# A change to a kernel

A Trainium2 kernel in Tile for eight cores. Each change is traced through the code before it is run; then its result is given, and at the end why.

## The inputs

From the reference program:

~~~python
kernel_name = 'mk_xattn_ffn_d1_seqx_r4_0c28ee'
~~~

The reference program's inputs, by name, type and shape, before any split over the cores:

~~~text
x: bfloat16 [8, 256, 256]
ctx_1024: bfloat16 [8, 256, 256]
L0_xattn_Wq: bfloat16 [256, 256]
L0_xattn_bq: bfloat16 [256]
L0_xattn_Wk: bfloat16 [256, 256]
L0_xattn_bk: bfloat16 [256]
L0_xattn_Wv: bfloat16 [256, 256]
L0_xattn_bv: bfloat16 [256]
L0_xattn_Wo: bfloat16 [256, 256]
L0_xattn_bo: bfloat16 [256]
L0_ffn_Wr: bfloat16 [8, 256]
L0_ffn_W1: bfloat16 [8, 1024, 256]
L0_ffn_b1: bfloat16 [8, 1024]
L0_ffn_W2: bfloat16 [8, 256, 1024]
L0_ffn_b2: bfloat16 [8, 256]
~~~

## The kernel

This version passes the check below.

~~~python
from concourse import mybir
from concourse.masks import make_identity
BF = mybir.dt.bfloat16
F32 = mybir.dt.float32
I32 = mybir.dt.int32
U32 = mybir.dt.uint32
A = mybir.AluOpType
AF = mybir.ActivationFunctionType
AX = mybir.AxisListType
E = mybir.EngineType
SAFE2 = 16.0 * 60.0 * 60.0
ALL = ("core_a", "core_b", "hbm")
def input_shard_spec():
    return {"x": (ALL, None, None), "ctx_1024": (ALL, None, None)}
def kernel(tc, ins, outs):
    nc = tc.nc
    out = outs[0]
    x = ins["x"][0]
    ctx = ins["ctx_1024"][0]
    Wq, Wk, Wv, Wo = (ins[f"L0_xattn_W{c}"][:, :] for c in "qkvo")
    bq, bv, bo = (ins[f"L0_xattn_b{c}"] for c in "qvo")
    Wr = ins["L0_ffn_Wr"][:, :]
    W1, b1 = ins["L0_ffn_W1"], ins["L0_ffn_b1"]
    W2, b2 = ins["L0_ffn_W2"], ins["L0_ffn_b2"]
    V, S, G, T = nc.vector, nc.scalar, nc.gpsimd, nc.tensor
    with (
        tc.sbuf_pool(name="const", bufs=1) as cp,
        tc.sbuf_pool(name="work", bufs=2) as wp,
        tc.psum_pool(name="ps", bufs=1) as pp,
        tc.manual_schedule(engines={E.PE, E.Activation, E.DVE, E.Pool}),
    ):
        BUFS = {"t": 4, "m": 1, "o": 1, "h": 1, "y": 1}
        def ps(tag, shape, dt, name):
            return pp.tile(shape, dt, name=name, tag=tag, bufs=BUFS[tag])
        ctxT = cp.tile([128, 2, 256], BF, name="ctxT")
        WvT = cp.tile([128, 2, 256], BF, name="WvT")
        WoT = cp.tile([128, 2, 256], BF, name="WoT")
        W1T = [cp.tile([128, 2, 1024], BF, name=f"W1T{e}") for e in range(8)]
        W2T = [cp.tile([128, 8, 256], BF, name=f"W2T{e}") for e in range(8)]
        xin = [cp.tile([128, 256], BF, name=f"xin{t}") for t in range(2)]
        Wqn = cp.tile([128, 2, 256], BF, name="Wqn")
        Wkn = cp.tile([128, 2, 256], BF, name="Wkn")
        Wrn = cp.tile([8, 256], BF, name="Wrn")
        b1n = cp.tile([64, 128], BF, name="b1n")
        b2n = cp.tile([8, 256], BF, name="b2n")
        bvB = cp.tile([128, 256], BF, name="bvB")
        boB = cp.tile([128, 256], BF, name="boB")
        bpad = cp.tile([1, 16, 32], BF, name="bpad")
        bcol = cp.tile([128, 4], F32, name="bcol")
        ident = cp.tile([128, 128], BF, name="ident")
        r2 = "(t p) c -> p t c"
        S.dma_start(xin[0][:], x[0:128, :])
        S.dma_start(Wkn[:], Wk.rearrange(r2, p=128))
        S.dma_start(Wqn[:], Wq.rearrange(r2, p=128))
        S.dma_start(bvB[:], bv[:].partition_broadcast(128))
        S.dma_start(boB[:], bo[:].partition_broadcast(128))
        nc.sync.dma_start_transpose(ctxT[:], ctx)
        nc.sync.dma_start_transpose(WvT[:], Wv)
        nc.sync.dma_start_transpose(WoT[:], Wo)
        for e in range(8):
            nc.sync.dma_start_transpose(W1T[e][:], W1[e])
            nc.sync.dma_start_transpose(W2T[e][:], W2[e])
        wz = cp.tile([128, 512], BF, name="wz")
        V.memset(wz[:], 0.0)
        make_identity(nc, ident[:])
        V.memset(bpad[:, :, 16:32], 0.0)
        G.dma_start(bpad[:, :, 0:16], bq[:].rearrange("(o h d) -> o h d", o=1, d=16))
        iota_i = cp.tile([128, 8], I32, name="iota_i")
        G.iota(iota_i[:], pattern=[[1, 8]], base=0, channel_multiplier=0)
        G.dma_start(xin[1][:], x[128:256, :])
        G.dma_start(Wrn[:], Wr)
        G.dma_start(b1n[:], b1[:, :].rearrange("e (t m) -> (e t) m", m=128))
        mhalf = cp.tile([128, 1], F32, name="mhalf")
        V.memset(mhalf[:], -0.5)
        ones = cp.tile([1, 256], BF, name="ones")
        V.memset(ones[:], 1.0)
        WkP = cp.tile([128, 2, 16, 32], BF, name="WkP")
        V.memset(WkP[:, :, :, 16:32], 0.0)
        WqP = cp.tile([128, 2, 16, 32], BF, name="WqP")
        V.memset(WqP[:, :, :, 16:32], 0.0)
        Vaug = cp.tile([128, 2, 16, 17], BF, name="Vaug")
        V.memset(Vaug[:, :, :, 16:17], 1.0)
        colones = cp.tile([128, 1], BF, name="colones")
        V.memset(colones[:], 1.0)
        blk = cp.tile([128, 4], BF, name="blk")
        V.memset(blk[:], 0.0)
        for j in range(4):
            V.memset(blk[32 * j : 32 * j + 32, j : j + 1], 1.0)
        identF = cp.tile([128, 128], F32, name="identF")
        V.tensor_copy(identF[:], ident[:])
        krow = cp.tile([128, 1], F32, name="krow")
        V.tensor_reduce(krow[:], identF[:].rearrange("p (a b) -> p a b", b=32)[:, :, 16], axis=AX.X, op=A.add)
        iota8 = cp.tile([128, 8], F32, name="iota8")
        V.tensor_copy(iota8[:], iota_i[:])
        dz = wp.tile([128, 1], F32, name="dz")
        S.copy(dz[:], mhalf[:])
        wu = ps("h", [128, 512], F32, "wu")
        def warm_pe(n):
            for _ in range(n):
                T.matmul(wu[:], wz[:, 0:128], wz[:], start=True, stop=True)
        warm_pe(7)
        bps = ps("m", [128, 4], F32, "bps")
        for g in range(4):
            T.matmul(bps[:, g : g + 1], bpad[:, 4 * g : 4 * g + 4, :].rearrange("o a b -> o (a b)"), ones[:, 0:1], start=True, stop=True)
        def pad_tr(nat, c, tag):
            p = ps(tag, [128, 2, 128], BF, "pw")
            for o in range(2):
                T.transpose(p[:, o, :], nat[:, o, c * 128 : c * 128 + 128], ident[:])
            return p
        def pad_copy(p, dst, c, eng):
            v = p[:].rearrange("p o (h d) -> p (o h) d", d=16)
            (eng.copy if eng is S else eng.tensor_copy)(dst[:, c, :, 0:16], v)
        def wslice(w, c, g):
            return w[:, c, 4 * g : 4 * g + 4, :].rearrange("p a b -> p (a b)")
        def q_mm(o, t, g):
            for c in range(2):
                T.matmul(o, wslice(WqP, c, g), xnT[t][:, c, :], start=(c == 0), stop=(c == 1))
        def ln_tiles(nm):
            return [wp.tile([128, n], F32, name=f"{p}{nm}") for p, n in (("st", 6), ("mv", 2), ("ve", 1), ("rs", 1))]
        def ln_finish(st, mv, ve, rs):
            V.tensor_scalar(ve[:], mv[:, 1:2], 1e-5, None, op0=A.add)
            G.tensor_tensor(rs[:], ve[:], mhalf[:], op=A.pow)
            return mv, rs
        def ln_stats(src, nm):
            st, mv, ve, rs = ln_tiles(nm)
            V.bn_stats(st[:], src[:])
            V.bn_aggr(mv[:], st[:])
            return ln_finish(st, mv, ve, rs)
        def ln_apply(dst, src, mv, rs):
            V.tensor_scalar(dst[:], src[:], mv[:, 0:1], rs[:, 0:1], op0=A.subtract, op1=A.mult)
        KT = cp.tile([128, 4, 256], BF, name="KT")
        xnT = [cp.tile([128, 2, 128], BF, name=f"xnT{t}") for t in range(2)]
        QT = cp.tile([128, 4, 2, 128], BF, name="QT")
        xn = [cp.tile([128, 256], BF, name=f"xn{t}") for t in range(2)]
        KS = cp.tile([128, 4, 256], BF, name="KS")
        QS = [cp.tile([128, 4, 128], BF, name=f"QS{t}") for t in range(2)]
        def k_mm(gp):
            kp = ps("to"[gp], [128, 2, 256], F32, "kp")
            for i in range(2):
                for c in range(2):
                    T.matmul(kp[:, i, :], wslice(WkP, c, 2 * gp + i), ctxT[:, c, :], start=(c == 0), stop=(c == 1))
            return kp
        def x_tr(t):
            xp = ps("t", [128, 2, 128], BF, "xp")
            for c in range(2):
                T.transpose(xp[:, c, :], xn[t][:, c * 128 : c * 128 + 128], ident[:])
            return xp
        a0 = ln_stats(xin[0], "a0")
        l1 = ln_tiles("a1")
        V.bn_stats(l1[0][:], xin[1][:])
        pk = [pad_tr(Wkn, c, "t") for c in range(2)]
        pq = [pad_tr(Wqn, c, "ty"[c]) for c in range(2)]
        pad_copy(pk[0], WkP, 0, V)
        pad_copy(pk[1], WkP, 1, S)
        V.bn_aggr(l1[1][:], l1[0][:])
        V.tensor_copy(bcol[:], bps[:])
        ln_apply(xn[0], xin[0], *a0)
        a1 = ln_finish(*l1)
        pad_copy(pq[0], WqP, 0, V)
        pad_copy(pq[1], WqP, 1, V)
        xp0 = x_tr(0)
        V.tensor_copy(xnT[0][:], xp0[:])
        k0 = k_mm(0)
        S.activation(KT[:, 0:2, :], k0[:], AF.Identity, bias=krow[:, 0:1])
        def q_half(t, gp, tags="ym"):
            qp = ps(tags[gp], [128, 2, 128], F32, f"qp{gp}")
            for i in range(2):
                q_mm(qp[:, i, :], t, 2 * gp + i)
            V.tensor_tensor(
                QT[:, 2 * gp : 2 * gp + 2, t, :], qp[:], bcol[:, 2 * gp : 2 * gp + 2].unsqueeze(2).to_broadcast([128, 2, 128]), op=A.add
            )
        q_half(0, 0)
        G.tensor_tensor(KS[:, 0:2, :], KT[:, 0:2, :], KT[:, 0:2, :], op=A.mult)
        k1 = k_mm(1)
        q_half(0, 1)
        G.tensor_tensor(QS[0][:], QT[:, :, 0, :], QT[:, :, 0, :], op=A.mult)
        V.tensor_scalar(KT[:, 2:4, :], k1[:], krow[:, 0:1], None, op0=A.add)
        ln_apply(xn[1], xin[1], *a1)
        G.tensor_tensor(KS[:, 2:4, :], KT[:, 2:4, :], KT[:, 2:4, :], op=A.mult)
        PT = cp.tile([128, 16, 2, 2, 128], BF, name="PT")
        Ops = [None, None]
        def sts(t, *ns):
            for n in ns:
                g0, j = 2 * (n // 4), n % 4
                tp = ps("t", [128, 2, 2, 128], F32, "tp")
                r = slice(32 * j, 32 * j + 32)
                for i in range(2):
                    for k in range(2):
                        T.matmul(tp[:, i, k, :], KT[r, g0 + i, k * 128 : k * 128 + 128], QT[r, g0 + i, t, :], start=True, stop=True)
                h0 = 8 * (n // 4) + j
                S.activation(PT[:, h0 : h0 + 5 : 4, :, t, :], tp[:], AF.Exp, scale=0.25)
        def pv(t, *ns, o=None):
            for n in ns:
                h0 = 8 * (n // 4) + n % 4
                for h in (h0, h0 + 4):
                    for k in range(2):
                        T.matmul((o or Ops[t])[:, h, 0:17], PT[:, h, k, t, :], Vaug[:, k, h, :], start=(k == 0), stop=(k == 1))
        def true_max_softmax():
            negI = wp.tile([128, 128], BF, name="negI")
            V.tensor_scalar(negI[:], ident[:], -1.0, None, op0=A.mult)
            stg = wp.tile([128, 2, 4, 128], BF, name="stg")
            V.memset(stg[:], 0.0)
            KD = cp.tile([128, 4, 4, 256], BF, name="KD")
            V.memset(KD[:], 0.0)
            for j in range(4):
                V.tensor_copy(KD[32 * j : 32 * j + 32, :, j, :], KT[32 * j : 32 * j + 32, :, :])
            for t in range(2):
                for g in range(4):
                    for j in (0, 2):
                        sp = ps("t", [128, 2, 256], F32, "sp")
                        T.matmul(sp[:].rearrange("p a b -> p (a b)"), QT[:, g, t, :], KD[:, g, j : j + 2, :].rearrange("p a b -> p (a b)"), start=True, stop=True)
                        V.tensor_reduce(stg[:, t, g, 32 * j + 16 : 32 * j + 49 : 32], sp[:], axis=AX.X, op=A.max)
            qm = wp.tile([128, 4, 2, 128], BF, name="qm")
            for gp in range(2):
                mT = ps("y", [128, 2, 2, 128], F32, "mT")
                for i in range(2):
                    for t in range(2):
                        T.matmul(mT[:, i, t, :], stg[:, t, 2 * gp + i, :], negI[:], start=True, stop=True)
                V.tensor_tensor(qm[:, 2 * gp : 2 * gp + 2, :, :], mT[:], QT[:, 2 * gp : 2 * gp + 2, :, :], op=A.add)
            for h in range(16):
                g, r = h // 4, slice(32 * (h % 4), 32 * (h % 4) + 32)
                tp = ps("t", [128, 2, 256], F32, "tpm")
                for k in range(2):
                    T.matmul(
                        tp[:, k, :], KT[r, g, k * 128 : k * 128 + 128], qm[r, g, :, :].rearrange("p a b -> p (a b)"), start=True, stop=True
                    )
                S.activation(PT[:, h, :, :, :].rearrange("p k t q -> p k (t q)"), tp[:], AF.Exp, scale=0.25)
        WrT = cp.tile([128, 2, 8], BF, name="WrT")
        b1T = cp.tile([128, 64], F32, name="b1T")
        sts(0, 0, 1)
        sts(0, 2, 3)
        vps = [ps("my"[k], [128, 256], F32, "vp") for k in range(2)]
        for k in range(2):
            for c in range(2):
                T.matmul(vps[k][:], ctxT[:, c, k * 128 : k * 128 + 128], WvT[:, c, :], start=(c == 0), stop=(c == 1))
        xp1 = ps("o", [128, 2, 128], BF, "xp1")
        for c in range(2):
            T.transpose(xp1[:, c, :], xn[1][:, c * 128 : c * 128 + 128], ident[:])
        V.tensor_copy(xnT[1][:], xp1[:])
        for k in range(2):
            V.tensor_tensor(
                Vaug[:, k, :, 0:16], vps[k][:].rearrange("p (h d) -> p h d", d=16), bvB[:].rearrange("p (h d) -> p h d", d=16), op=A.add
            )
        xb = [cp.tile([128, 256], F32, name=f"xb{t}") for t in range(2)]
        for t in range(2):
            G.tensor_tensor(xb[t][:], xin[t][:], boB[:], op=A.add)
        sts(0, 4, 5)
        q_half(1, 0, "my")
        q_half(1, 1, "my")
        Ops[0] = ps("o", [128, 16, 32], F32, "Ops0")
        pv(0, 0, 1)
        sts(0, 6, 7)
        wrp = ps("y", [128, 80], BF, "wrp")
        for c in range(2):
            T.transpose(wrp[:, 8 * c : 8 * c + 8], Wrn[:, c * 128 : c * 128 + 128], ident[0:8, 0:8])
        T.transpose(wrp[:, 16:80], b1n[:], ident[0:64, 0:64])
        V.tensor_copy(WrT[:].rearrange("p a b -> p (a b)"), wrp[:, 0:16])
        V.tensor_copy(b1T[:], wrp[:, 16:80])
        V.tensor_tensor(QS[1][:], QT[:, :, 1, :], QT[:, :, 1, :], op=A.mult)
        warm_pe(1)
        pv(0, 2, 3)
        sts(1, 0, 1)
        nrm = ps("m", [128, 4, 4, 4], F32, "nrm")
        for i, (src, w) in enumerate(((KS, 0), (KS, 1), (QS[0], 0), (QS[1], 0))):
            for g in range(4):
                T.matmul(nrm[:, i, g, :], src[:, g, w * 128 : w * 128 + 128], blk[:], start=True, stop=True)
        nm = wp.tile([128, 2], BF, name="nm")
        V.tensor_reduce(nm[:], nrm[:].rearrange("p (a b) g j -> p a (b g j)", a=2), axis=AX.X, op=A.max)
        pv(0, 4, 5)
        sts(1, 2, 3)
        warm_pe(1)
        pv(0, 6, 7)
        G.dma_start(b2n[:], b2[:, :])
        x1 = [cp.tile([128, 256], F32, name=f"x1{t}") for t in range(2)]
        x2 = [cp.tile([128, 256], F32, name=f"x2{t}") for t in range(2)]
        x2T = [cp.tile([128, 2, 128], BF, name=f"x2T{t}") for t in range(2)]
        x2L = [cp.tile([128, 2, 128], BF, name=f"x2L{t}") for t in range(2)]
        wgt = [cp.tile([128, 8], F32, name=f"wgt{t}") for t in range(2)]
        acc = [cp.tile([128, 256], F32, name=f"acc{t}") for t in range(2)]
        OT = [cp.tile([128, 2, 128], BF, name=f"OT{t}") for t in range(2)]
        On = [cp.tile([128, 256], BF, name=f"On{t}") for t in range(2)]
        lb = [ln_tiles(f"b{t}") for t in range(2)]
        def tail_norm(t, o):
            rec = wp.tile([128, 16], F32, name="rec")
            V.reciprocal(rec[:], o[:, :, 16])
            V.tensor_tensor(
                On[t][:].rearrange("p (h d) -> p h d", d=16),
                o[:, :, 0:16],
                rec[:].unsqueeze(2).to_broadcast([128, 16, 16]),
                op=A.mult,
            )
        def tail_tr(t):
            op_ = ps("m", [128, 2, 128], BF, "op_")
            for c in range(2):
                T.transpose(op_[:, c, :], On[t][:, c * 128 : c * 128 + 128], ident[:])
            V.tensor_copy(OT[t][:], op_[:])
        def tail_wo(t):
            xo = ps("m", [128, 256], F32, "xo")
            for c in range(2):
                T.matmul(xo[:], OT[t][:, c, :], WoT[:, c, :], start=(c == 0), stop=(c == 1))
            V.tensor_tensor(x1[t][:], xo[:], xb[t][:], op=A.add)
            st, mv, ve, rs = lb[t]
            V.bn_stats(st[:], x1[t][:])
            V.bn_aggr(mv[:], st[:])
            ln_finish(st, mv, ve, rs)
        box = {}
        def tail_x2(t):
            xp = ps("m", [128, 2, 128], F32, "xp2")
            for c in range(2):
                T.transpose(xp[:, c, :], x2[t][:, c * 128 : c * 128 + 128], identF[:])
            V.tensor_copy(x2T[t][:], xp[:])
            box["xp", t] = xp
        def tail_lo(t):
            V.tensor_tensor(x2L[t][:], box["xp", t][:], x2T[t][:], op=A.subtract)
        def route_a(t):
            lg = ps("m", [128, 8], F32, "lg")
            for i, src in enumerate((x2T[t], x2L[t])):
                for c in range(2):
                    T.matmul(lg[:], src[:, c, :], WrT[:, c, :], start=(i + c == 0), stop=(i + c == 2))
            sc = wp.tile([128, 8], F32, name="sc")
            m8 = wp.tile([128, 8], F32, name="m8")
            i8 = wp.tile([128, 8], U32, name="i8")
            V.tensor_copy(sc[:], lg[:])
            V.max(m8[:], sc[:])
            V.max_index(i8[:], m8[:], sc[:])
            d = wp.tile([128, 1], F32, name="d")
            V.tensor_tensor(d[:], m8[:, 1:2], m8[:, 0:1], op=A.subtract)
            fi = wp.tile([128, 2], F32, name="fi")
            V.tensor_copy(fi[:], i8[:, 0:2])
            return d, fi
        def route_b(t, d, fi):
            th = wp.tile([128, 1], F32, name="th")
            S.activation(th[:], d[:], AF.Tanh, scale=0.5)
            w12 = wp.tile([128, 2], F32, name="w12")
            V.tensor_scalar(w12[:, 0:1], th[:], -0.5, 0.5, op0=A.mult, op1=A.add)
            V.tensor_scalar(w12[:, 1:2], th[:], 0.5, 0.5, op0=A.mult, op1=A.add)
            oh = wp.tile([128, 2, 8], F32, name="oh")
            for k in range(2):
                V.tensor_scalar(oh[:, k, :], iota8[:], fi[:, k : k + 1], w12[:, k : k + 1], op0=A.is_equal, op1=A.mult)
            V.tensor_tensor(wgt[t][:], oh[:, 0, :], oh[:, 1, :], op=A.add)
            wgb = wp.tile([128, 8], BF, name=f"wgb{t}")
            V.tensor_copy(wgb[:], wgt[t][:])
            return wgb
        def route_c(t, wgb):
            wTp = ps("m", [8, 128], BF, "wTp")
            T.transpose(wTp[:], wgb[:], ident[:])
            wT = wp.tile([8, 128], BF, name="wT")
            V.tensor_copy(wT[:], wTp[:])
            return wT
        def route_d(t, wT):
            b2p = ps("m", [128, 256], F32, "b2p")
            T.matmul(b2p[:], wT[:], b2n[:], start=True, stop=True)
            V.tensor_tensor(acc[t][:], b2p[:], x1[t][:], op=A.add)
        nt = ps("y", [1, 2, 128], F32, "nt")
        for i in range(2):
            T.matmul(nt[:, i, :], nm[:, i : i + 1], ident[:], start=True, stop=True)
        n2 = wp.tile([1, 2], F32, name="n2")
        V.tensor_reduce(n2[:], nt[:], axis=AX.X, op=A.max)
        bnd = wp.tile([1, 1], F32, name="bnd")
        G.tensor_tensor(bnd[:], n2[:, 0:1], n2[:, 1:2], op=A.mult)
        flag = wp.tile([1, 1], I32, name="flag")
        G.tensor_scalar(flag[:], bnd[:], SAFE2, None, op0=A.is_gt)
        tail_norm(0, Ops[0])
        sts(1, 4, 5)
        warm_pe(1)
        tail_tr(0)
        sts(1, 6, 7)
        tail_wo(0)
        ln_apply(x2[0], x1[0], lb[0][1], lb[0][3])
        unsafe = nc.values_load(
            flag[0:1, 0:1], engines=[E.PE, E.DVE, E.Activation, E.Pool], skip_runtime_bounds_check_because="a comparison writes 0 or 1"
        )
        with tc.If(unsafe != 0, preferred_fallthrough_block=True):
            true_max_softmax()
            o0 = ps("m", [128, 16, 32], F32, "Ofb")
            pv(0, *range(8), o=o0)
            tail_norm(0, o0)
            tail_tr(0)
            tail_wo(0)
            ln_apply(x2[0], x1[0], lb[0][1], lb[0][3])
        Ops[1] = ps("o", [128, 16, 32], F32, "Ops1")
        pv(1, 0, 1, 2, 3)
        tail_x2(0)
        pv(1, 4, 5, 6, 7)
        tail_norm(1, Ops[1])
        tail_lo(0)
        fin = [cp.tile([128, 256], BF, name=f"fin{t}") for t in range(2)]
        warm = wp.tile([128, 1], F32, name="warm")
        S.activation(warm[:], mhalf[:], AF.Gelu)
        def w1_half(t, e, hT, half):
            ph = ps("t", [128, 4, 128], F32, "ph")
            for i in range(4):
                m = 4 * half + i
                for c in range(2):
                    T.matmul(ph[:, i, :], W1T[e][:, c, m * 128 : m * 128 + 128], x2T[t][:, c, :], start=(c == 0), stop=(c == 1))
            if half == 0:
                for i in range(4):
                    S.activation(hT[:, i, :], ph[:, i, :], AF.Gelu, bias=b1T[:, e * 8 + i : e * 8 + i + 1])
            else:
                hb = wp.tile([128, 4, 128], F32, name="hb")
                V.tensor_tensor(hb[:], ph[:], b1T[:, e * 8 + 4 : e * 8 + 8].unsqueeze(2).to_broadcast([128, 4, 128]), op=A.add)
                S.activation(hT[:, 4:8, :], hb[:], AF.Gelu)
        def w2_mm(t, e, hT):
            py = ps("y", [128, 256], F32, "py")
            for m in range(8):
                T.matmul(py[:], hT[:, m, :], W2T[e][:, m, :], start=(m == 0), stop=(m == 7))
            return py
        def w2_acc(t, e, py, last):
            dst = fin if last else acc
            V.scalar_tensor_tensor(dst[t][:], py[:], wgt[t][:, e : e + 1], acc[t][:], op0=A.mult, op1=A.add)
        def f0():
            box["r0"] = route_a(0)
        def f1():
            box["wgb0"] = route_b(0, *box["r0"])
        def f2():
            tail_tr(1)
        def f3():
            box["wT0"] = route_c(0, box["wgb0"])
        def f4():
            tail_wo(1)
        def f5():
            route_d(0, box["wT0"])
        def f6():
            ln_apply(x2[1], x1[1], lb[1][1], lb[1][3])
        def f7():
            tail_x2(1)
            tail_lo(1)
        def f8():
            box["r1"] = route_a(1)
        def f9():
            box["wgb1"] = route_b(1, *box["r1"])
        def f10():
            box["wT1"] = route_c(1, box["wgb1"])
        def f11():
            route_d(1, box["wT1"])
        side = {
            (0, 0): [f0],
            (0, 1): [f2, f1],
            (0, 2): [],
            (1, 0): [f3, f4],
            (1, 1): [f5],
            (1, 2): [],
            (2, 0): [f6],
            (2, 1): [f7],
            (3, 0): [f8],
            (3, 1): [f9],
            (4, 0): [f10],
            (4, 1): [f11],
        }
        order = [(0, 0), (0, 1), (0, 2), (0, 3), (1, 0), (1, 1), (1, 2), (1, 3), (0, 4), (0, 5), (1, 4), (0, 6), (0, 7), (1, 5), (1, 6), (1, 7)]
        hTs = []
        def run_w2(u):
            t, e = order[u]
            w2_acc(t, e, w2_mm(t, e, hTs[u]), e == 7)
        for u, (t, e) in enumerate(order):
            hTs.append(wp.tile([128, 8, 128], BF, name="hT", bufs=4))
            for half in range(2):
                w1_half(t, e, hTs[u], half)
                for f in side.get((u, half), ()):
                    f()
            if 1 <= u < 14:
                run_w2(u - 1)
        run_w2(13)
        run_w2(14)
        run_w2(15)
        every = [cp.tile([128, 8, 256], BF, name=f"every{t}") for t in range(2)]
        ov = out[:, :, :].rearrange("r (t p) h -> t p r h", p=128)
        for t in range(2):
            G.tensor_copy(every[t][:, 0, 0:8], fin[0][:, 0:8])
        with tc.collective(replica_groups=[list(range(8))], shared_outs=[every[0][:], every[1][:]], sems=2) as cc:
            for t in range(2):
                cc.remote_dma_broadcast_einops(every[t][:], fin[t][:], remote_sem=cc.sems[t], repeat="R p f -> S p R f")
                cc.wait_inc(cc.sems[t], 16, acquire=[every[t][:]])
                nc.sync.dma_start(ov[t], every[t][:])
~~~

## The check

Each version is built for the chip and then run in the instruction-level simulator with its race detector on. The run must end, and the outputs must be finite and agree with the reference within bounds. A version can fail by a data race, a semaphore race, a deadlock, NaN or inf, wrong values, a read of memory that it has not written, or a refusal by the build. The simulator fills memory that was never written with NaN and refuses most reads of bytes that still belong to an earlier tile. Tile gives a tile its slot at its first write; tiles of one tag take their slots in the order in which the code first writes them, while other ready work may be reordered; a deadlock over slots is found when the kernel is built.

## Change 1, to the kernel above

~~~diff
--- before.py
+++ after.py
@@ -44,7 +44,7 @@
         b1n = cp.tile([64, 128], BF, name="b1n")
         b2n = cp.tile([8, 256], BF, name="b2n")
         bvB = cp.tile([128, 256], BF, name="bvB")
-        boB = cp.tile([128, 256], BF, name="boB")
+        bo1 = cp.tile([1, 256], BF, name="bo1")
         bpad = cp.tile([1, 16, 32], BF, name="bpad")
         bcol = cp.tile([128, 4], F32, name="bcol")
         ident = cp.tile([128, 128], BF, name="ident")
@@ -52,15 +52,13 @@
         S.dma_start(xin[0][:], x[0:128, :])
         S.dma_start(Wkn[:], Wk.rearrange(r2, p=128))
         S.dma_start(Wqn[:], Wq.rearrange(r2, p=128))
-        S.dma_start(bvB[:], bv[:].partition_broadcast(128))
-        S.dma_start(boB[:], bo[:].partition_broadcast(128))
         nc.sync.dma_start_transpose(ctxT[:], ctx)
         nc.sync.dma_start_transpose(WvT[:], Wv)
         nc.sync.dma_start_transpose(WoT[:], Wo)
         for e in range(8):
             nc.sync.dma_start_transpose(W1T[e][:], W1[e])
             nc.sync.dma_start_transpose(W2T[e][:], W2[e])
-        wz = cp.tile([128, 512], BF, name="wz")
+        wz = cp.tile([128, 256], BF, name="wz")
         V.memset(wz[:], 0.0)
         make_identity(nc, ident[:])
         V.memset(bpad[:, :, 16:32], 0.0)
@@ -94,11 +92,13 @@
         V.tensor_copy(iota8[:], iota_i[:])
         dz = wp.tile([128, 1], F32, name="dz")
         S.copy(dz[:], mhalf[:])
+        S.dma_start(bvB[:], bv[:].partition_broadcast(128))
+        S.dma_start(bo1[:], bo[:].unsqueeze(0))
         wu = ps("h", [128, 512], F32, "wu")
         def warm_pe(n):
             for _ in range(n):
-                T.matmul(wu[:], wz[:, 0:128], wz[:], start=True, stop=True)
-        warm_pe(7)
+                T.matmul(wu[:, 0:256], wz[:, 0:128], wz[:], start=True, stop=True)
+        warm_pe(14)
         bps = ps("m", [128, 4], F32, "bps")
         for g in range(4):
             T.matmul(bps[:, g : g + 1], bpad[:, 4 * g : 4 * g + 4, :].rearrange("o a b -> o (a b)"), ones[:, 0:1], start=True, stop=True)
@@ -116,16 +116,16 @@
             for c in range(2):
                 T.matmul(o, wslice(WqP, c, g), xnT[t][:, c, :], start=(c == 0), stop=(c == 1))
         def ln_tiles(nm):
-            return [wp.tile([128, n], F32, name=f"{p}{nm}") for p, n in (("st", 6), ("mv", 2), ("ve", 1), ("rs", 1))]
-        def ln_finish(st, mv, ve, rs):
-            V.tensor_scalar(ve[:], mv[:, 1:2], 1e-5, None, op0=A.add)
-            G.tensor_tensor(rs[:], ve[:], mhalf[:], op=A.pow)
+            return [wp.tile([128, n], F32, name=f"{p}{nm}") for p, n in (("st", 6), ("mv", 2), ("rs", 1))]
+        def ln_finish(st, mv, rs):
+            V.tensor_scalar(mv[:, 1:2], mv[:, 1:2], 1e-5, None, op0=A.add)
+            G.tensor_tensor(rs[:], mv[:, 1:2], mhalf[:], op=A.pow)
             return mv, rs
         def ln_stats(src, nm):
-            st, mv, ve, rs = ln_tiles(nm)
+            st, mv, rs = ln_tiles(nm)
             V.bn_stats(st[:], src[:])
             V.bn_aggr(mv[:], st[:])
-            return ln_finish(st, mv, ve, rs)
+            return ln_finish(st, mv, rs)
         def ln_apply(dst, src, mv, rs):
             V.tensor_scalar(dst[:], src[:], mv[:, 0:1], rs[:, 0:1], op0=A.subtract, op1=A.mult)
         KT = cp.tile([128, 4, 256], BF, name="KT")
@@ -233,6 +233,10 @@
         for k in range(2):
             for c in range(2):
                 T.matmul(vps[k][:], ctxT[:, c, k * 128 : k * 128 + 128], WvT[:, c, :], start=(c == 0), stop=(c == 1))
+        for c in range(2):
+            T.matmul(wu[:, 256 + 8 * c : 264 + 8 * c], Wrn[:, c * 128 : c * 128 + 128], ident[0:8, 0:8], start=True, stop=True)
+        T.matmul(wu[:, 272:336], b1n[:], ident[0:64, 0:64], start=True, stop=True)
+        warm_pe(2)
         xp1 = ps("o", [128, 2, 128], BF, "xp1")
         for c in range(2):
             T.transpose(xp1[:, c, :], xn[1][:, c * 128 : c * 128 + 128], ident[:])
@@ -241,35 +245,26 @@
             V.tensor_tensor(
                 Vaug[:, k, :, 0:16], vps[k][:].rearrange("p (h d) -> p h d", d=16), bvB[:].rearrange("p (h d) -> p h d", d=16), op=A.add
             )
-        xb = [cp.tile([128, 256], F32, name=f"xb{t}") for t in range(2)]
-        for t in range(2):
-            G.tensor_tensor(xb[t][:], xin[t][:], boB[:], op=A.add)
         sts(0, 4, 5)
+        warm_pe(2)
+        sts(0, 6, 7)
         q_half(1, 0, "my")
         q_half(1, 1, "my")
+        V.tensor_tensor(QS[1][:], QT[:, :, 1, :], QT[:, :, 1, :], op=A.mult)
         Ops[0] = ps("o", [128, 16, 32], F32, "Ops0")
-        pv(0, 0, 1)
-        sts(0, 6, 7)
-        wrp = ps("y", [128, 80], BF, "wrp")
-        for c in range(2):
-            T.transpose(wrp[:, 8 * c : 8 * c + 8], Wrn[:, c * 128 : c * 128 + 128], ident[0:8, 0:8])
-        T.transpose(wrp[:, 16:80], b1n[:], ident[0:64, 0:64])
-        V.tensor_copy(WrT[:].rearrange("p a b -> p (a b)"), wrp[:, 0:16])
-        V.tensor_copy(b1T[:], wrp[:, 16:80])
-        V.tensor_tensor(QS[1][:], QT[:, :, 1, :], QT[:, :, 1, :], op=A.mult)
+        pv(0, 0, 1, 2, 3)
+        sts(1, 0, 1)
         warm_pe(1)
-        pv(0, 2, 3)
-        sts(1, 0, 1)
+        pv(0, 4, 5)
+        sts(1, 2, 3)
+        pv(0, 6, 7)
         nrm = ps("m", [128, 4, 4, 4], F32, "nrm")
         for i, (src, w) in enumerate(((KS, 0), (KS, 1), (QS[0], 0), (QS[1], 0))):
             for g in range(4):
                 T.matmul(nrm[:, i, g, :], src[:, g, w * 128 : w * 128 + 128], blk[:], start=True, stop=True)
         nm = wp.tile([128, 2], BF, name="nm")
-        V.tensor_reduce(nm[:], nrm[:].rearrange("p (a b) g j -> p a (b g j)", a=2), axis=AX.X, op=A.max)
-        pv(0, 4, 5)
-        sts(1, 2, 3)
-        warm_pe(1)
-        pv(0, 6, 7)
+        V.tensor_copy(WrT[:].rearrange("p a b -> p (a b)"), wu[:, 256:272])
+        V.tensor_copy(b1T[:], wu[:, 272:336])
         G.dma_start(b2n[:], b2[:, :])
         x1 = [cp.tile([128, 256], F32, name=f"x1{t}") for t in range(2)]
         x2 = [cp.tile([128, 256], F32, name=f"x2{t}") for t in range(2)]
@@ -290,22 +285,25 @@
                 op=A.mult,
             )
         def tail_tr(t):
-            op_ = ps("m", [128, 2, 128], BF, "op_")
+            op_ = ps("ym"[t], [128, 2, 128], BF, "op_")
             for c in range(2):
                 T.transpose(op_[:, c, :], On[t][:, c * 128 : c * 128 + 128], ident[:])
             V.tensor_copy(OT[t][:], op_[:])
-        def tail_wo(t):
-            xo = ps("m", [128, 256], F32, "xo")
-            for c in range(2):
-                T.matmul(xo[:], OT[t][:, c, :], WoT[:, c, :], start=(c == 0), stop=(c == 1))
-            V.tensor_tensor(x1[t][:], xo[:], xb[t][:], op=A.add)
-            st, mv, ve, rs = lb[t]
-            V.bn_stats(st[:], x1[t][:])
+        def tail_res(t, xo):
+            T.matmul(xo[:], ident[:], xin[t][:], start=True, stop=False)
+            T.matmul(xo[:], ones[:, 0:128], bo1[:], start=False, stop=False)
+        def tail_wo(t, xo):
+            for c in range(2):
+                T.matmul(xo[:], OT[t][:, c, :], WoT[:, c, :], start=False, stop=(c == 1))
+            st, mv, rs = lb[t]
+            V.bn_stats(st[:], xo[:])
             V.bn_aggr(mv[:], st[:])
-            ln_finish(st, mv, ve, rs)
+            ln_finish(st, mv, rs)
+        def ps_xo(t):
+            return ps("mo"[t], [128, 256], F32, "xo")
         box = {}
         def tail_x2(t):
-            xp = ps("m", [128, 2, 128], F32, "xp2")
+            xp = ps("ym"[t], [128, 2, 128], F32, "xp2")
             for c in range(2):
                 T.transpose(xp[:, c, :], x2[t][:, c * 128 : c * 128 + 128], identF[:])
             V.tensor_copy(x2T[t][:], xp[:])
@@ -351,34 +349,38 @@
             b2p = ps("m", [128, 256], F32, "b2p")
             T.matmul(b2p[:], wT[:], b2n[:], start=True, stop=True)
             V.tensor_tensor(acc[t][:], b2p[:], x1[t][:], op=A.add)
-        nt = ps("y", [1, 2, 128], F32, "nt")
+        tail_norm(0, Ops[0])
+        V.tensor_reduce(nm[:], nrm[:].rearrange("p (a b) g j -> p a (b g j)", a=2), axis=AX.X, op=A.max)
+        sts(1, 4, 5)
+        nt = wu[0:1, 256:512].rearrange("p (a b) -> p a b", a=2)
+        tail_tr(0)
         for i in range(2):
             T.matmul(nt[:, i, :], nm[:, i : i + 1], ident[:], start=True, stop=True)
         n2 = wp.tile([1, 2], F32, name="n2")
-        V.tensor_reduce(n2[:], nt[:], axis=AX.X, op=A.max)
+        V.tensor_reduce(n2[:], nt, axis=AX.X, op=A.max)
         bnd = wp.tile([1, 1], F32, name="bnd")
         G.tensor_tensor(bnd[:], n2[:, 0:1], n2[:, 1:2], op=A.mult)
         flag = wp.tile([1, 1], I32, name="flag")
         G.tensor_scalar(flag[:], bnd[:], SAFE2, None, op0=A.is_gt)
-        tail_norm(0, Ops[0])
-        sts(1, 4, 5)
-        warm_pe(1)
-        tail_tr(0)
+        xo0 = ps_xo(0)
+        tail_res(0, xo0)
         sts(1, 6, 7)
-        tail_wo(0)
-        ln_apply(x2[0], x1[0], lb[0][1], lb[0][3])
+        tail_wo(0, xo0)
+        warm_pe(2)
         unsafe = nc.values_load(
             flag[0:1, 0:1], engines=[E.PE, E.DVE, E.Activation, E.Pool], skip_runtime_bounds_check_because="a comparison writes 0 or 1"
         )
         with tc.If(unsafe != 0, preferred_fallthrough_block=True):
             true_max_softmax()
-            o0 = ps("m", [128, 16, 32], F32, "Ofb")
+            o0 = ps("t", [128, 16, 32], F32, "Ofb")
             pv(0, *range(8), o=o0)
             tail_norm(0, o0)
             tail_tr(0)
-            tail_wo(0)
-            ln_apply(x2[0], x1[0], lb[0][1], lb[0][3])
+            tail_res(0, xo0)
+            tail_wo(0, xo0)
         Ops[1] = ps("o", [128, 16, 32], F32, "Ops1")
+        ln_apply(x2[0], xo0, lb[0][1], lb[0][2])
+        S.copy(x1[0][:], xo0[:])
         pv(1, 0, 1, 2, 3)
         tail_x2(0)
         pv(1, 4, 5, 6, 7)
@@ -401,7 +403,7 @@
                 V.tensor_tensor(hb[:], ph[:], b1T[:, e * 8 + 4 : e * 8 + 8].unsqueeze(2).to_broadcast([128, 4, 128]), op=A.add)
                 S.activation(hT[:, 4:8, :], hb[:], AF.Gelu)
         def w2_mm(t, e, hT):
-            py = ps("y", [128, 256], F32, "py")
+            py = ps("yh"[e % 2], [128, 256], F32, "py")
             for m in range(8):
                 T.matmul(py[:], hT[:, m, :], W2T[e][:, m, :], start=(m == 0), stop=(m == 7))
             return py
@@ -417,11 +419,14 @@
         def f3():
             box["wT0"] = route_c(0, box["wgb0"])
         def f4():
-            tail_wo(1)
+            box["xo1"] = ps_xo(1)
+            tail_res(1, box["xo1"])
+            tail_wo(1, box["xo1"])
         def f5():
             route_d(0, box["wT0"])
         def f6():
-            ln_apply(x2[1], x1[1], lb[1][1], lb[1][3])
+            ln_apply(x2[1], box["xo1"], lb[1][1], lb[1][2])
+            V.tensor_copy(x1[1][:], box["xo1"][:])
         def f7():
             tail_x2(1)
             tail_lo(1)
~~~

### Trace

1. The diff, in order.
 - `boB` [128,256] becomes `bo1` [1,256]. The `bvB` load moves later on the Activation queue.
 - `wz` shrinks to 256 columns. `warm_pe` writes only `wu[:, 0:256]`, and its first call goes from 7 to 14.
 - `ve` goes; `ln_finish` adds epsilon in place on `mv[:, 1:2]`.
 - `Wr` and `b1` are transposed by plain matmuls into `wu[:, 256:336]` (tag "h"); `wrp` goes.
 - `xb` goes. `sts`, `q_half`, `pv`, `nrm` and `QS[1]` are reordered.
 - `op_` moves to "ym"[t], `xo` to "mo"[t], `xp2` to "ym"[t].
 - `tail_res` opens the `xo` accumulation with the residual and `bo`.
 - `nt` becomes a view of `wu[0:1, 256:512]`.
 - The fallback's `o0` moves to tag "t". `x1` is copied from `xo`.
 - `py` alternates between "y" and "h".

2. Shapes of the new `wu` matmuls. `Wrn[:, c*128:c*128+128]` is [8,128] and `ident[0:8, 0:8]` is [8,8], giving [128,8] at columns 256:264 and 264:272. `b1n` is [64,128] with a [64,64] identity, giving [128,64] at 272:336. These are the layouts that the old `wrp[:, 0:16]` and `wrp[:, 16:80]` had. Output is fp32 in one bank, and identity products are exact. All 128 partitions are written before `V.tensor_copy(WrT..., wu[:, 256:272])` and `V.tensor_copy(b1T[:], wu[:, 272:336])`.

3. Can the later `warm_pe` calls spoil columns 256:336? Each uses `start=True` on `wu[:, 0:256]`. The Trainium skill's PSUM page says the first matmul of a group clears the written bits of the whole bank, not its data, and bytes outside the output keep their values. Nothing accumulates in `wu`, since every matmul there is start and stop. Columns 256:336 therefore survive.

4. `nt` overlaps 256:336 on partition 0. Both copies to `WrT` and `b1T` stand in the code before `T.matmul(nt[:, i, :], ...)`, and both touch the same tile `wu`, so Tile orders the write after the reads. `nt[:, i, :]` has columns 256:384 and 384:512; `nm[:, i:i+1]` as stationary gives one output partition. `V.tensor_reduce(n2[:], nt)` reads [1,2,128], all written. PE warm-ups against Vector reads in this bank are same-tile, same-bank pairs, which Tile serializes.

5. Tag "h" has one slot. The last use of `wu` is `warm_pe(2)` just before `values_load`. The first `py` on "h" is e=1, in the main loop. No `warm_pe` follows, so the slot frees.

6. Tag "m", one slot, in order of first write: `bps`, `qp1`, `vps[0]`, `qp0` of t=1, `nrm`, `xo0`, `lg`, `op_` of t=1, `wTp`, `b2p`, `xp2` of t=1, and then the t=1 routing tiles. Is `nrm` finished before `xo0`? Its reduce into `nm` is written after `tail_norm(0)` and before `tail_res(0, xo0)`. `xo0` lives until `ln_apply(x2[0], xo0, ...)` and `S.copy(x1[0][:], xo0[:])`; between its first write and those lines no tile of "m" is made. The fallback uses "t" and "y" only, which explains why `o0` left "m". `lg` comes in `f0`, later.

7. Tag "y": `pq[1]`, `qp0`, `vps[1]`, `qp1` of t=1, `op_` of t=0, inside the If `mT` and `op_`, then `xp2` of t=0, then `py` for even e. `xp2` of t=0 is last read by `tail_lo(0)`, before the main loop. The first `py` (u=0, e=0) is issued by `run_w2(0)` at u=1, so there is no cycle. Middle trip u=5: `run_w2(4)`, which is (1,0), uses "y"; the previous "y" tile was read by its own `w2_acc`. Last, `run_w2(15)`, e=7, uses "h" after `run_w2(14)`, e=6, on "y".

8. Tag "o": `k1`, `xp1`, `Ops0`, `Ops1`, `xo1`. `tail_norm(0)` reads `Ops0` before `pv(1, ...)` writes `Ops1`. `tail_norm(1)` precedes the loop, and `xo1` is first written in `f4` at (1,0). Its readers are `bn_stats` and the two lines of `f6`; no further "o" tile follows. The bank count is still 4+1+1+1+1 = 8.

9. The accumulation in `xo`. `tail_res`: identity × `xin[t]` with start, then `ones[:, 0:128]` [1,128] × `bo1` [1,256] without start, giving `bo` on every partition. `tail_wo` adds two more without start, the last with stop. The sum x + bo + O·Wo equals the old `x1`. `sts(1, 6, 7)` between them writes "t" banks, so no start clears this bank. If the fallback runs, `tail_res(0, xo0)` starts the same bank again and overwrites, so the residual is not counted twice. All operands are bf16 into fp32.

10. Could the K=1 and K=128 matmuls in one bank collide? The hazard stated is for different row tiles of one tiling mode; here both start at row 0 and overlap in the array. `wrp` took K=8 and K=64 the same way.

11. `ln_finish`: `ln_tiles` now returns three tiles, and `l1`, `ln_stats` and `lb` unpack three. `lb[0][2]` and `lb[1][2]` are `rs`. `V.tensor_scalar(mv[:, 1:2], mv[:, 1:2], 1e-5, ...)` reads and writes identical addresses. `ln_apply` reads `mv[:, 0:1]`, untouched. The fallback reruns `bn_aggr`, so epsilon is added once per aggregate. The Pool power reads only SBUF.

12. `ln_apply(x2[0], xo0, ...)` on Vector and `S.copy` on Activation read one bank. Two reads by different engines do collide on the chip, but Tile's bank tracker serializes any two engines in one bank of one tensor. For t=1 both are Vector. `bn_stats` of 256 fp32 columns from PSUM takes a single PSUM input.

13. Data of moved code. `sts(0, 6, 7)` needs only t=0 of `QT`. `QS[1]` follows both `q_half(1, ...)`, and `nrm` follows it. `sts(1, 0, 1)` comes after `q_half(1, 1)`. `pv(0, 0, 1, 2, 3)` follows `sts(0, ...)` and `Vaug`. `route_d(0)` reads `x1[0]` after `S.copy`; `route_d(1)` at (4,1) reads `x1[1]` after `f6` at (2,0). No use of `xb`, `boB` or `wrp` remains.

14. `bvB` is now loaded after `S.copy(dz[:], mhalf[:])`; the `Vaug` add waits on it by tile tracking. `bo[:].unsqueeze(0)` is [1,256], matching `bo1`. SBUF use falls.

15. Weighing: no fault was found. The riskiest access is `xo0`, an accumulation held on "m" across the If and restarted inside it. The restart in `tail_res(0, xo0)` with `start=True`, and moving `o0` to "t", close it. Next is the reuse of `wu` for three purposes, closed by disjoint columns and by the copies preceding `nt`. The forecast is that the version passes.

Verdict before the run: it passes the check (chance of passing: 88 in 100).

### Result

The version passed the check.

## Why change 1 passed

A near version deadlocked:

~~~text
concourse.bass_interp.DeadlockException: Deadlock detected!
Tile b2p_859 (needed by I-860, InstMatmult from kernel.py::350) is waiting for a slot of tag 'm' of pool 'ps' (bufs=1); all of that tag's slots are held by xo_838.
If the tiles on a line above must be live at the same time, raise bufs= for their tag or give some of them another tag.
Core 0, ins I-861, InstTensorTensor from kernel.py::351 deadlocked waiting for instruction I-860, InstMatmult from kernel.py::350 to complete in instruction I-861
Core 0, ins I-863, InstMatmult from kernel.py::408 deadlocked waiting for instruction I-860, InstMatmult from kernel.py::350 to start in instruction I-863
[cut]
~~~

From that version to this one:

~~~diff
--- before.py
+++ after.py
@@ -286,5 +286,5 @@
             )
         def tail_tr(t):
-            op_ = ps("yo"[t], [128, 2, 128], BF, "op_")
+            op_ = ps("ym"[t], [128, 2, 128], BF, "op_")
             for c in range(2):
                 T.transpose(op_[:, c, :], On[t][:, c * 128 : c * 128 + 128], ident[:])
@@ -300,9 +300,9 @@
             V.bn_aggr(mv[:], st[:])
             ln_finish(st, mv, rs)
-        def ps_xo():
-            return ps("m", [128, 256], F32, "xo")
+        def ps_xo(t):
+            return ps("mo"[t], [128, 256], F32, "xo")
         box = {}
         def tail_x2(t):
-            xp = ps("yo"[t], [128, 2, 128], F32, "xp2")
+            xp = ps("ym"[t], [128, 2, 128], F32, "xp2")
             for c in range(2):
                 T.transpose(xp[:, c, :], x2[t][:, c * 128 : c * 128 + 128], identF[:])
@@ -363,5 +363,5 @@
         flag = wp.tile([1, 1], I32, name="flag")
         G.tensor_scalar(flag[:], bnd[:], SAFE2, None, op0=A.is_gt)
-        xo0 = ps_xo()
+        xo0 = ps_xo(0)
         tail_res(0, xo0)
         sts(1, 6, 7)
@@ -420,5 +420,5 @@
             box["wT0"] = route_c(0, box["wgb0"])
         def f4():
-            box["xo1"] = ps_xo()
+            box["xo1"] = ps_xo(1)
             tail_res(1, box["xo1"])
             tail_wo(1, box["xo1"])
~~~

The easiest place to break is the life of `xo1`. `f4` writes it in unit 1, half 0. Its last readers, `ln_apply(x2[1], box["xo1"], ...)` and `V.tensor_copy(x1[1][:], box["xo1"][:])`, stand in `f6`, unit 2, half 0. Between them `f5` calls `route_d(0)`, which needs the single "m" slot for `b2p`. `return ps("mo"[t], [128, 256], F32, "xo")` with `ps_xo(1)` puts `xo1` on "o". `Ops1` was last read there by `tail_norm(1)`, and no later tile uses that tag.

The near version made `xo` on "m" for both t. Its message says `b2p_859` waits for tag 'm', held by `xo_838`. I-861, the `acc` add on Vector, waits for I-860. The two `f6` reads that would free the slot come later on Vector, so the circle closes; I-863 on the PE, likely a `py` matmul, also waits behind I-860. The rule is the message's: tiles live together need more buffers or another tag. That deadlock yields no program.

The earlier passing kernel also had `xo` on "m", but `tail_wo` itself ended its use with `V.tensor_tensor(x1[t][:], xo[:], xb[t][:], op=A.add)`, before `b2p`.

On a chip. No chip run of this version is shown, and a pass in the simulator leaves that open.

The trace in hindsight. Step 8 decided it: it puts `xo1` on "o", names its last readers in `f6`, and finds no later "o" tile; step 6 lists "m" with `b2p` and without `xo1`. Neither says that `b2p` falls inside `xo1`'s life, and step 15 ranks `xo0` as riskiest instead.
Step 6 is false in "The fallback uses "t" and "y" only": `tail_res(0, xo0)` and `tail_wo(0, xo0)` also write `xo0` on "m"; only its new tiles are on "t" and "y".
Step 13 is true of `QT` in "needs only t=0 of `QT`", but leaves out that `sts` also reads `KT`, written earlier.
The pass settles the slot order when the kernel is built and the `wu` reuse in the simulator; whether its run entered the fallback is not shown.

To carry over. When a change makes a PSUM tile live longer by dropping its early copy to SBUF, check on the in-order engines whether another tile of the same one-slot tag is first written before that tile's last read.
